# A change to a kernel

A Trainium2 kernel in Tile for eight cores. Each change is traced through the code before it is run; then its result is given, and at the end why.

## The inputs

From the reference program:

~~~python
kernel_name = 'mk_audio_tower_d1_tok_audfeat256_r4_b3420e'
~~~

The reference program's inputs, by name, type and shape, before any split over the cores:

~~~text
x: bfloat16 [64, 256, 128]
L0_tok_filt: bfloat16 [8, 128]
L0_tok_W_k: bfloat16 [1024, 64]
L0_tok_b_k: bfloat16 [64]
L0_attn_x_mix: bfloat16 [6, 64]
L0_attn_W_r: bfloat16 [64, 64]
L0_attn_W_k: bfloat16 [64, 64]
L0_attn_W_v: bfloat16 [64, 64]
L0_attn_W_o: bfloat16 [64, 64]
L0_attn_A_w: bfloat16 [64, 64]
L0_attn_B_w: bfloat16 [64, 64]
L0_attn_b_w: bfloat16 [64]
L0_attn_A_a: bfloat16 [64, 64]
L0_attn_B_a: bfloat16 [64, 64]
L0_attn_b_a: bfloat16 [64]
L0_attn_A_g: bfloat16 [64, 128]
L0_attn_B_g: bfloat16 [128, 64]
L0_attn_k_k: bfloat16 [64]
L0_attn_k_a: bfloat16 [64]
L0_attn_r_k: bfloat16 [64]
L0_attn_gn_w: bfloat16 [64]
L0_attn_gn_b: bfloat16 [64]
L0_ffn_gamma: bfloat16 [64]
L0_ffn_beta: bfloat16 [64]
L0_ffn_Wr: bfloat16 [64, 8]
L0_ffn_br: bfloat16 [8]
L0_ffn_W1: bfloat16 [8, 64, 128]
L0_ffn_b1: bfloat16 [8, 128]
L0_ffn_W2: bfloat16 [8, 128, 64]
L0_ffn_b2: bfloat16 [8, 64]
~~~

## The kernel

This version passes the check below.

~~~python
import numpy as np
import ml_dtypes
import concourse.bass as bass
from concourse import mybir
F32 = mybir.dt.float32
F16 = mybir.dt.float16
BF16 = mybir.dt.bfloat16
I32 = mybir.dt.int32
U16 = mybir.dt.uint16
ACT = mybir.ActivationFunctionType
OP = mybir.AluOpType
DECAY_SCALE = -0.6065306597126334
KSH = 56.0 * float(np.log(2.0))
NLEV = 7
def _bc(ap, dim, n):
    shape = list(ap.shape)
    shape[dim] = n
    return ap.broadcast_to(shape)
def input_shard_spec():
    return {"x": (("core_a", "core_b", "hbm"), None, None)}
def _consts():
    i = np.arange(128)
    ident = np.eye(128)
    half = (i[:, None] // 64) == (i[None, :] // 64)
    cblk = np.eye(128) - half / 64.0
    tri = (i[:, None] <= i[None, :]) * 1.0
    avg2 = np.zeros((128, 2))
    avg2[:64, 0] = 1 / 64.0
    avg2[64:, 1] = 1 / 64.0
    ones = np.full((128, 128), 1 / 128.0)
    blk = half * 1.0
    c64 = np.eye(64) - 1 / 64.0
    cdup = np.tile(c64, (2, 2))
    idup = np.tile(np.eye(64), (2, 2))
    d8 = (i[:, None] // 8 == np.arange(8)[None, :]) * 1.0
    pack = np.concatenate([ident, cblk, tri, ones, blk, cdup, idup, avg2, d8], axis=1).astype(np.float16)
    strict = (i[:, None] < i[None, :]) * 1
    incl = (i[:, None] <= i[None, :]) * 1
    maskA = np.concatenate([strict, incl, strict, incl], axis=1).astype(np.uint16)
    lev = []
    for n in range(NLEV):
        s = 1 << n
        j = np.array([c for c in range(128) if (c // s) % 2 == 0])
        m = ((i[:, None] // (2 * s)) == (j[None, :] // (2 * s))) & ((i[:, None] // s) % 2 == 1)
        lev.append(m.astype(np.uint16))
    masks = np.concatenate([maskA] + lev, axis=1)
    return pack, masks
def kernel(tc, ins, outs):
    nc = tc.nc
    out = outs[0]
    pack, masks = _consts()
    c_pack = nc.inline_tensor(pack, name="cpack")
    c_id = nc.inline_tensor(np.eye(128).astype(ml_dtypes.bfloat16), name="cid")
    c_mask = nc.inline_tensor(masks, name="cmask")
    c_fill = nc.inline_tensor(np.tile(np.eye(128), (1, 8)).astype(np.float16), name="cfill")
    A = lambda n: ins["L0_attn_" + n]
    Fn = lambda n: ins["L0_ffn_" + n]
    x = ins["x"]
    SHARE = {"he0": ("big", 2), "he1": ("big", 2)}
    for a, b in (("og", "t1"), ("amt", "sgt"), ("r16", "tw"), ("sqo", "sqk"), ("sqh", "sqk"), ("h2s", "asb"), ("yg", "tw"), ("repa", "rep"),
                 ("repo", "rep"), ("reph", "rep"), ("gt6", "gt"), ("gt7", "gt"), ("svb", "gt"), ("sq", "sqk"), ("repk", "sgt")):
        SHARE[a] = (b, 1)
    for e in range(8):
        for hh in range(2):
            SHARE[f"zs{hh}{e}"] = ("zs", 5)
    ZP = ((2, 0, 2, 0), (0, 0, 0, 2))
    with tc.sbuf_pool(name="const", bufs=1) as cp, tc.sbuf_pool(name="work", bufs=1) as work, tc.psum_pool(
        name="ps0", bufs=3
    ) as pp0, tc.psum_pool(name="ps1", bufs=3) as pp1, tc.psum_pool(name="ps2", bufs=2) as pp2:
        pools = [pp0, pp1, pp2]
        def psq(q, shape, dt=F32):
            return pools[q].tile(shape, dt, name=f"ps{q}", tag=f"ps{q}")
        def ctile(shape, dt, name):
            return cp.tile(shape, dt, name=name)
        xtok = [ctile([128, 2, 4, 128], BF16, f"xtok{q}") for q in range(2)]
        def xload(q, eng):
            for hh in range(2):
                eng.dma_start(
                    out=xtok[q][:, hh], in_=x[4 * hh + 2 * q : 4 * hh + 2 * q + 2, :, :].flatten().rearrange("(p f) -> p f", p=128)
                )
        identb = ctile([128, 128], BF16, "identb")
        wk = ctile([128, 8, 64], BF16, "wk")
        filt = ctile([8, 128], BF16, "filt")
        cpk = ctile([128, pack.shape[1]], F16, "cpk")
        NBIG = 7
        ident, cblk, tri, ones128, blkc, cdup, idup = (cpk[:, 128 * k : 128 * k + 128] for k in range(NBIG))
        avg2f = cpk[:, 128 * NBIG : 128 * NBIG + 2]
        d8 = cpk[0:64, 128 * NBIG + 2 : 128 * NBIG + 10]
        wall = ctile([64, 8, 64], BF16, "wall")
        aat = ctile([64, 64], BF16, "aat")
        ba = ctile([64, 64], BF16, "ba")
        bsrc = ctile([64, 5, 64], BF16, "bsrc")
        mk = ctile([128, 512 + 64 * NLEV], U16, "mk")
        xload(0, nc.sync)
        nc.scalar.dma_start(out=identb[:], in_=c_id[:, :])
        nc.scalar.dma_start(out=filt[:], in_=ins["L0_tok_filt"][:, :])
        nc.scalar.dma_start(out=wk[:], in_=ins["L0_tok_W_k"][:, :].rearrange("(f d) k -> d f k", f=8))
        xload(1, nc.sync)
        nc.sync.dma_start(out=cpk[:], in_=c_pack[:, :])
        nc.sync.dma_start(out=aat[:], in_=A("A_a")[:, :])
        nc.sync.dma_start(out=ba[:], in_=A("B_a")[:, :])
        nc.sync.dma_start(out=wall[:, 1], in_=A("A_w")[:, :])
        nc.sync.dma_start(out=wall[:, 2], in_=A("W_k")[:, :])
        nc.sync.dma_start(out=wall[:, 0], in_=A("W_r")[:, :])
        nc.sync.dma_start(out=wall[:, 3], in_=A("W_v")[:, :])
        nc.sync.dma_start(out=bsrc[:, 0], in_=A("B_w")[:, :])
        nc.sync.dma_start(out=mk[:], in_=c_mask[:, :])
        nc.sync.dma_start(out=wall[:, 6:8], in_=A("A_g")[:, :].rearrange("k (g m) -> k g m", g=2))
        nc.sync.dma_start(out=bsrc[:, 1:3], in_=A("B_g")[:, :].rearrange("(g k) m -> k g m", g=2))
        nc.sync.dma_start(out=bsrc[:, 3], in_=A("W_o")[:, :])
        NA = 9
        vrowa = ctile([NA, 128], BF16, "vrowa")
        vb = lambda ap: _bc(ap.unsqueeze(1), 1, 2)
        mix = A("x_mix")
        nc.gpsimd.dma_start(out=vrowa[0:5, :], in_=vb(mix[0:5, :]))
        nc.gpsimd.dma_start(out=vrowa[5:6, :], in_=vb(mix[3:4, :]))
        nc.gpsimd.dma_start(out=vrowa[6:8, :], in_=vb(_bc(mix[5:6, :], 0, 2)))
        nc.gpsimd.dma_start(out=vrowa[8:9, :], in_=vb(ins["L0_tok_b_k"][:].unsqueeze(0)))
        VN = [A("b_a"), A("k_k"), A("k_a"), A("r_k"), A("gn_w"), A("gn_b"), Fn("gamma"), Fn("beta")]
        NV = len(VN)
        vrow = ctile([NV, 128], BF16, "vrow")
        for k, v in enumerate(VN):
            nc.gpsimd.dma_start(out=vrow[k : k + 1, :], in_=vb(v[:].unsqueeze(0)))
        V_BA, V_KK, V_KA, V_RK, V_GW, V_GB, V_GAM, V_BET = range(NV)
        bwrow = ctile([128, 128], BF16, "bwrow")
        nc.gpsimd.dma_start(out=bwrow[:], in_=_bc(_bc(A("b_w")[:].unsqueeze(0).unsqueeze(1), 0, 128), 1, 2))
        w1 = ctile([128, 8, 128], BF16, "w1")
        w2 = ctile([128, 8, 64], BF16, "w2")
        b1r = ctile([8, 128], BF16, "b1r")
        w1bd = ctile([128, 2, 8, 128], F16, "w1bd")
        wr = ctile([128, 8], BF16, "wr")
        brb = ctile([128, 8], BF16, "brb")
        b2r = ctile([64, 64], BF16, "b2r")
        xT = [ctile([128, 2, 520], BF16, f"xT{q}") for q in range(2)]
        Asb = [work.tile([128, 4, 8, 128], F16, name=f"Asb{q}", tag=f"big_{q}", bufs=2) for q in range(2)]
        Esb = [[[ctile([128, 4, 128], F16, f"Esb{q}{hh}_{n}") for n in range(NLEV)] for hh in range(2)] for q in range(2)]
        XX = [[ctile([128, 1152], F16, f"XX{q}{hh}") for hh in range(2)] for q in range(2)]
        S0 = [ctile([128, 2, 128], BF16, f"S0{q}") for q in range(2)]
        E2 = [ctile([128, 4, 130], BF16, f"E2{q}") for q in range(2)]
        hs = [ctile([128, 2, 258], F16, f"hs{q}") for q in range(2)]
        hcp = [ctile([128, 512], F16, f"hcp{q}") for q in range(2)]
        xnb = [ctile([128, 512], F16, f"xn{q}") for q in range(2)]
        ygs_ = [ctile([128, 512], F16, f"ygs{q}") for q in range(2)]
        c2 = lambda t: t[:, 0:496].rearrange("p (a b) -> p a b", a=2)
        ysb = [[ctile([128, 4, 64], BF16, f"ysb{q}{hh}") for hh in range(2)] for q in range(2)]
        wbd = ctile([128, 2, 8, 128], F16, "wbd")
        bd = ctile([128, 5, 128], F16, "bd")
        kc = ctile([128, 2], F32, "kc")
        dum = work.tile([128, 512], F16, name="dum", tag="ygb_1", bufs=1)
        nc.vector.memset(dum[:], 0.0)
        nc.vector.memset(xT[0][:, :, 512:520], 0.0)
        nc.vector.memset(xT[1][:, :, 512:520], 0.0)
        nc.vector.memset(kc[:, 0:1], KSH)
        nc.vector.memset(kc[:, 1:2], -KSH)
        for q in range(2):
            nc.vector.memset(hs[q][:, :, 0:1], 0.0)
        act0 = ctile([128, 1], F32, "act0")
        nc.scalar.activation(act0[:], kc[:, 0:1], ACT.Tanh)
        nc.vector.memset(wbd[:], 0.0)
        nc.vector.memset(bd[:], 0.0)
        def fill(q, n):
            for hh in range(2):
                if n < 0:
                    nc.sync.dma_start(out=XX[q][hh][:, 0:1024], in_=c_fill[:, :])
                else:
                    nc.sync.dma_start(out=Esb[q][hh][n][:], in_=c_fill[:, 0:512].rearrange("p (k i) -> p k i", k=4))
        def warm(n):
            wp = psq(2, [128, 512])
            for _ in range(n):
                nc.tensor.matmul(wp[:], lhsT=dum[:, 0:128], rhs=dum[:], start=True, stop=True)
        filtT = ctile([128, 8], BF16, "filtT")
        wc = ctile([128, 8, 64], F16, "wc")
        def xtrans(q):
            tps = []
            for hh in range(2):
                tp = psq(q, [128, 4, 128], BF16)
                for j in range(4):
                    nc.tensor.transpose(tp[:, j], xtok[q][:, hh, j], identb[:])
                tps.append(tp)
            return tps
        def xcopy(q, tps, engs):
            for hh in range(2):
                dst = xT[q][:, hh, 0:512].rearrange("d (p j) -> d j p", j=4)
                (nc.vector.tensor_copy if engs[hh] == "v" else nc.scalar.copy)(dst, tps[hh][:])
        def wtq(q, shape, dt, name):
            tag, n = SHARE.get(name, (name, 1))
            return work.tile(shape, dt, name=f"{name}_{q}", tag=f"{tag}_{q}", bufs=n)
        reps = {}
        def rs_stats(q, sq, nm):
            st = psq(q, [128, 4, 2])
            for c in range(4):
                nc.tensor.matmul(st[:, c], lhsT=sq[:, 128 * c : 128 * c + 128], rhs=avg2f, start=True, stop=True)
            return st
        def rs_steps(q, st, scale, eps, op, nm, wide=False):
            xx = wtq(q, [128, 8], F32, "nx" + nm)
            yy = wtq(q, [128, 8], F32, "ny" + nm)
            tt = wtq(q, [128, 8], F32, "nt" + nm)
            uu = wtq(q, [128, 8], F32, "nu" + nm)
            rep = wtq(q, [128, 8], F32 if wide else F16, "rp" + nm)
            reps[q, nm] = rep
            V = nc.vector
            return [
                lambda: V.tensor_scalar(xx[:], st[:].rearrange("p a b -> p (a b)"), scale, eps, OP.mult, op),
                lambda: V.tensor_scalar(yy[:].bitcast(I32), xx[:].bitcast(I32), -0.5, 1597463007.0, OP.mult, OP.add),
                lambda: V.tensor_mul(tt[:], yy[:], yy[:]),
                lambda: V.tensor_mul(tt[:], tt[:], xx[:]),
                lambda: V.tensor_scalar(uu[:], tt[:], 0.375, -1.25, OP.mult, OP.add),
                lambda: V.tensor_mul(uu[:], uu[:], tt[:]),
                lambda: V.scalar_tensor_tensor(rep[:], uu[:], 1.875, yy[:], OP.add, OP.mult),
            ]
        def rs_bcast(q, nm, wide=False):
            rep = reps[q, nm]
            bc = psq(q, [128, 512])
            for c in range(4):
                for k in range(2):
                    nc.tensor.matmul(
                        bc[64 * k : 64 * k + 64, 128 * c : 128 * c + 128], lhsT=_bc(rep[:, 2 * c + k : 2 * c + k + 1], 1, 64),
                        rhs=ident32[:] if wide else ident, start=True, stop=True,
                    )
            return bc
        vec8 = ctile([128, NA], F32, "vec8")
        h_ = [work.tile([128, 512], F16, name=f"h_{q}", tag=f"h_{q}", bufs=1) for q in range(2)]
        aaT = ctile([64, 64], BF16, "aaT")
        vcab = ctile([64, 2, 64], F16, "vcab")
        rm = ctile([64, 2], F32, "rm")
        wm = ctile([64, 2, 8, 64], F16, "wm")
        vec = ctile([128, NV], F32, "vec")
        nkk = ctile([128, 4], F32, "nkk")
        col = lambda k: vec[:, k : k + 1]
        bsf = ctile([64, 4, 64], F16, "bsf")
        rkbd = ctile([128, 128], F16, "rkbd")
        ident32 = ctile([128, 128], F32, "ident32")
        def conv_mm(q, hp, lo, hi):
            for k in range(lo, hi):
                f, hh = divmod(k, 2)
                nc.tensor.matmul(
                    hp[64 * hh : 64 * hh + 64], lhsT=wc[:, f], rhs=xT[q][:, hh, f : f + 512],
                    start=(f == 0), stop=(f == 7),
                )
        def relu(q, hp):
            nc.scalar.activation(h_[q][:], hp[:], ACT.Relu, bias=vec8[:, 8:9])
            nc.gpsimd.tensor_copy(c2(hcp[q]), h_[q][:].rearrange("p (a b) -> p a b", a=2)[:, :, 0:248])
        def center(q):
            hc = psq(q, [128, 512])
            nc.tensor.matmul(hc[:], lhsT=cblk, rhs=h_[q][:], start=True, stop=True)
            sq = wtq(q, [128, 512], BF16, "sq")
            nc.scalar.activation(sq[:], hc[:], ACT.Square)
            return sq
        def hsmul(q, bc):
            nc.vector.tensor_tensor(
                out=hs[q][:, :, 1:257], in0=h_[q][:].rearrange("p (a b) -> p a b", a=2),
                in1=bc[:].rearrange("p (a b) -> p a b", a=2), op=OP.mult,
            )
        def wmul(lo, hi, src):
            nc.vector.tensor_tensor(
                out=wm[:, 1, lo:hi], in0=src, in1=_bc(vec8[0:64, lo:hi].unsqueeze(2), 2, 64), op=OP.mult
            )
            nc.vector.tensor_sub(wm[:, 0, lo:hi], src, wm[:, 1, lo:hi])
        def wprod(d, lo, hi):
            wps = psq(2, [128, hi - lo, 64])
            nc.tensor.matmul(
                wps[:].rearrange("p a b -> p (a b)"), lhsT=cdup[0:64],
                rhs=wm[:, d, lo:hi].rearrange("p a b -> p (a b)"), start=True, stop=True,
            )
            return wps
        def wstore(d, lo, hi, wps):
            nc.scalar.copy(wbd[0:64, d, lo:hi, 0:64], wps[0:64])
            nc.scalar.copy(wbd[64:128, d, lo:hi, 64:128], wps[64:128])
        P = [{}, {}]
        def proj_q(q, k, pq):
            pr = psq(pq, [128, 2, 256])
            nc.tensor.matmul(pr[:], lhsT=wbd[:, 0, k], rhs=hs[q][:, :, 1:257], start=True, stop=False)
            nc.tensor.matmul(pr[:], lhsT=wbd[:, 1, k], rhs=hs[q][:, :, 0:256], start=False, stop=True)
            return pr[:].rearrange("p a b -> p (a b)")
        def pairs_q(q, m, hh, pq):
            sl = slice(64 * hh, 64 * hh + 64)
            am = psq(pq, [128, 4, 128])
            src = P[q]["bt"] if m < 2 else P[q]["kt"]
            ar = P[q]["ar"]
            for c in range(2):
                for p in range(2):
                    cg = 2 * p + c
                    nc.tensor.matmul(
                        am[:, 2 * c + p], lhsT=src[sl, 128 * cg : 128 * cg + 128], rhs=ar[sl, cg, m % 2],
                        start=True, stop=True,
                    )
            msk = _bc(mk[:, 128 * m : 128 * m + 128].unsqueeze(1), 1, 4)
            if m % 2 == 0:
                nc.vector.copy_predicated(Asb[q][:, m, 4 * hh : 4 * hh + 4], msk, am[:])
                return
            amt = wtq(q, [128, 4, 128], F32, "amt")
            nc.scalar.copy(amt[:], am[:])
            nc.gpsimd.affine_select(
                out=Asb[q][:, m, 4 * hh : 4 * hh + 4], in_=amt[:], pattern=[[0, 4], [1, 128]], compare_op=OP.is_ge,
                fill=0.0, base=0, channel_multiplier=-1,
            )
        v4 = lambda t: t.rearrange("p (a b) -> p a b", a=4)
        def s_w(q):
            pw = proj_q(q, 1, q)
            tw = P[q]["tw"] = wtq(q, [128, 512], F16, "tw")
            nc.scalar.activation(tw[:], pw, ACT.Tanh)
        def s_k(q):
            pk = proj_q(q, 2, q)
            sqk = P[q]["sqk"] = wtq(q, [128, 512], BF16, "sqk")
            nc.scalar.activation(sqk[:], pk, ACT.Square, scale=col(V_KK))
            P[q]["pk"] = pk
        def s_ksb(q):
            ksb = P[q]["ksb"] = wtq(q, [128, 512], F16, "ksb")
            nc.scalar.copy(ksb[:], P[q]["pk"])
        def s_p2(q):
            tw = P[q]["tw"]
            p2 = psq(q, [128, 4, 128])
            for c in range(4):
                nc.tensor.matmul(p2[:, c], lhsT=tw[:, 128 * c : 128 * c + 128], rhs=bd[:, 0], start=True, stop=False)
                nc.tensor.matmul(p2[:, c], lhsT=ones128, rhs=bwrow[:], start=False, stop=True)
            sgt = P[q]["sgt"] = wtq(q, [128, 4, 128], F32, "sgt")
            nc.scalar.activation(sgt[:], p2[:], ACT.Tanh, scale=0.5)
        def s_sg(q):
            sg = P[q]["sg"] = wtq(q, [128, 4, 128], F16, "sg")
            nc.vector.tensor_scalar(sg[:], P[q]["sgt"][:], 0.5, 0.5, OP.mult, OP.add)
            cum = P[q]["cum"] = psq(q, [128, 4, 128])
            for c in range(4):
                nc.tensor.matmul(cum[:, c], lhsT=sg[:, c], rhs=tri, start=True, stop=True)
        def s_exp(q):
            cum = P[q]["cum"]
            E3 = P[q]["E3"] = wtq(q, [128, 512], BF16, "E3")
            nc.scalar.activation(
                E3[:], cum[:].rearrange("p a b -> p (a b)"), ACT.Exp, bias=kc[:, 1:2], scale=-DECAY_SCALE
            )
            nc.scalar.activation(E2[q][:, :, 1:129], cum[:], ACT.Exp, bias=kc[:, 0:1], scale=DECAY_SCALE)
        def s_a(q):
            pa = proj_q(q, 4, q)
            ath = wtq(q, [128, 512], F16, "ath")
            nc.scalar.activation(ath[:], pa, ACT.Tanh, bias=nkk[:, 3:4], scale=0.5)
            asb = P[q]["asb"] = wtq(q, [128, 512], F16, "asb")
            nc.gpsimd.tensor_scalar(asb[:], ath[:], -0.5, -0.5, OP.mult, OP.add)
            t1 = P[q]["t1"] = wtq(q, [128, 512], F16, "t1")
            nc.gpsimd.tensor_scalar(t1[:], ath[:], nkk[:, 2:3], nkk[:, 1:2], OP.mult, OP.add)
        def s_st(q):
            st = rs_stats(q, P[q]["sqk"], "k")
            P[q]["nk"] = rs_steps(q, st, 64.0, 1e-24, OP.max, "k", wide=True)
        def s_nk(q, lo, hi):
            for f in P[q]["nk"][lo:hi]:
                f()
        def s_bck(q):
            P[q]["bck"] = rs_bcast(q, "k", True)
        def s_kf(q):
            kf = P[q]["kf"] = wtq(q, [128, 512], F16, "kf")
            nc.vector.tensor_mul(kf[:], P[q]["ksb"][:], P[q]["t1"][:])
        def s_kkn(q):
            D = P[q]
            kkn = D["kkn"] = wtq(q, [128, 512], F16, "kkn")
            nc.vector.scalar_tensor_tensor(kkn[:], D["ksb"][:], nkk[:, 0:1], D["bck"][:], OP.mult, OP.mult)
            aab = wtq(q, [128, 512], F16, "aab")
            nc.vector.tensor_mul(aab[:], kkn[:], D["asb"][:])
            bt = D["bt"] = wtq(q, [128, 512], BF16, "bt")
            nc.vector.tensor_mul(bt[:], aab[:], D["E3"][:])
            ar = D["ar"] = wtq(q, [128, 4, 2, 128], BF16, "ar")
            nc.vector.tensor_mul(ar[:, :, 0], v4(kkn[:]), E2[q][:, :, 0:128])
        def s_kt(q):
            kt = P[q]["kt"] = wtq(q, [128, 512], BF16, "kt")
            nc.vector.tensor_mul(kt[:], P[q]["kf"][:], P[q]["E3"][:])
        def s_ar1(q):
            D = P[q]
            pr = proj_q(q, 0, 2)
            r16 = wtq(q, [128, 512], F16, "r16")
            nc.scalar.copy(r16[:], pr)
            nc.vector.tensor_mul(D["ar"][:, :, 1], v4(r16[:]), E2[q][:, :, 1:129])
            rk = D["rk"] = wtq(q, [128, 512], F16, "rk")
            nc.gpsimd.tensor_mul(rk[:], r16[:], D["kf"][:])
        for q in range(2):
            nc.gpsimd.memset(Asb[q][:, 0].bitcast(F32), 0.0)
            nc.gpsimd.memset(S0[q][:], 0.0)
            nc.gpsimd.memset(E2[q][:, :, 0:1], 2.0**56)
        ET = mybir.EngineType
        with tc.manual_schedule(engines={ET.PE, ET.Activation, ET.DVE}):
            warm(5)
            tp0 = xtrans(0)
            xcopy(0, tp0, "vs")
            warm(2)
            fps = psq(1, [128, 8], BF16)
            nc.tensor.transpose(fps[:], filt[:], identb[0:8, 0:8])
            nc.vector.tensor_copy(filtT[:], fps[:])
            nc.vector.tensor_tensor(out=wc[:], in0=wk[:], in1=_bc(filtT[:].unsqueeze(2), 2, 64), op=OP.mult)
            tp1 = xtrans(1)
            xcopy(1, tp1, "vs")
            hp0 = psq(0, [128, 512])
            conv_mm(0, hp0, 0, 16)
            vps8 = psq(2, [128, NA], BF16)
            nc.tensor.transpose(vps8[:], vrowa[:], identb[0:NA, 0:NA])
            nc.vector.tensor_copy(vec8[:], vps8[:])
            relu(0, hp0)
            hp1 = psq(1, [128, 512])
            conv_mm(1, hp1, 0, 2)
            aps = psq(2, [64, 64], BF16)
            nc.tensor.transpose(aps[:], aat[:], identb[0:64, 0:64])
            nc.vector.tensor_copy(aaT[:], aps[:])
            conv_mm(1, hp1, 2, 6)
            abps = psq(2, [64, 64])
            nc.tensor.matmul(abps[:], lhsT=aaT[:], rhs=ba[:], start=True, stop=True)
            nc.vector.tensor_copy(vcab[:, 1], abps[:])
            sq0 = center(0)
            wmul(0, 4, wall[:, 0:4])
            conv_mm(1, hp1, 6, 10)
            st0 = rs_stats(0, sq0, "a")
            stp = rs_steps(0, st0, 1.0, 1e-5, OP.add, "a")
            wmul(4, 5, vcab[:, 1:2])
            w0 = wprod(0, 0, 5)
            w1_ = wprod(1, 0, 5)
            for f in stp:
                f()
            conv_mm(1, hp1, 10, 16)
            wstore(0, 0, 5, w0)
            bc0 = rs_bcast(0, "a")
            hsmul(0, bc0)
            wstore(1, 0, 5, w1_)
            relu(1, hp1)
            bps_ = psq(2, [128, 64])
            nc.tensor.matmul(bps_[:], lhsT=idup[0:64], rhs=bsrc[:, 0], start=True, stop=True)
            nc.vector.tensor_copy(bd[0:64, 0, 0:64], bps_[0:64])
            nc.vector.tensor_copy(bd[64:128, 0, 64:128], bps_[64:128])
            vps = psq(2, [128, NV], BF16)
            nc.tensor.transpose(vps[:], vrow[:], identb[0:NV, 0:NV])
            nc.vector.tensor_copy(vec[:], vps[:])
            nc.vector.tensor_scalar(nkk[:, 0:1], col(V_KK), -1.0, None, OP.mult)
            nc.vector.tensor_scalar(nkk[:, 1:2], col(V_KA), -0.5, 1.0, OP.mult, OP.add)
            nc.vector.tensor_scalar(nkk[:, 2:3], col(V_KA), 0.5, None, OP.mult)
            nc.vector.tensor_scalar(nkk[:, 3:4], col(V_BA), 0.5, None, OP.mult)
            s_w(0)
            nc.vector.tensor_copy(ident32[:], ident)
            sq1 = center(1)
            s_k(0)
            s_p2(0)
            st1 = rs_stats(1, sq1, "a")
            stp1 = rs_steps(1, st1, 1.0, 1e-5, OP.add, "a")
            s_ksb(0)
            s_st(0)
            s_a(0)
            for f in stp1[0:3]:
                f()
            s_nk(0, 0, 1)
            stp1[3]()
            s_nk(0, 1, 2)
            stp1[4]()
            s_nk(0, 2, 3)
            stp1[5]()
            s_nk(0, 3, 4)
            stp1[6]()
            bc1 = rs_bcast(1, "a")
            s_nk(0, 4, 5)
            s_sg(0)
            s_nk(0, 5, 7)
            s_exp(0)
            hsmul(1, bc1)
            nc.vector.reduce_sum(rm[:, 0:1], wall[:, 3], axis=mybir.AxisListType.X)
            nc.vector.tensor_scalar(rm[:, 0:1], rm[:, 0:1], -1.0 / 64, None, OP.mult)
            nc.vector.tensor_scalar(vcab[:, 0], wall[:, 3], rm[:, 0:1], None, OP.add)
            wmul(5, 6, vcab[:, 0:1])
            wmul(6, 8, wall[:, 6:8])
            s_w(1)
            s_bck(0)
            s_k(1)
            s_kf(0)
            s_kkn(0)
            s_p2(1)
            s_st(1)
            pairs_q(0, 0, 0, 0)
            s_nk(1, 0, 1)
            pairs_q(0, 0, 1, 0)
            s_a(1)
            s_nk(1, 1, 2)
            s_sg(1)
            w0 = wprod(0, 5, 8)
            w1_ = wprod(1, 5, 8)
            s_nk(1, 2, 5)
            s_exp(1)
            s_ksb(1)
            s_nk(1, 5, 7)
            s_bck(1)
            wstore(0, 5, 8, w0)
            wstore(1, 5, 8, w1_)
            s_kf(1)
            s_kkn(1)
            pairs_q(1, 0, 0, 1)
            pairs_q(1, 0, 1, 1)
        nc.gpsimd.tensor_scalar(rkbd[:], blkc, col(V_RK), 0.0, OP.mult, OP.add)
        def gprep():
            nc.vector.reduce_sum(rm[:, 1:2], bsrc[:, 3], axis=mybir.AxisListType.X)
            nc.vector.tensor_scalar(rm[:, 1:2], rm[:, 1:2], -1.0 / 64, None, OP.mult)
            nc.vector.tensor_copy(bsf[:, 0:3], bsrc[:, 1:4])
            nc.vector.tensor_scalar(bsf[:, 3], bsrc[:, 3], rm[:, 1:2], None, OP.add)
            bps4 = psq(2, [128, 4, 64])
            nc.tensor.matmul(
                bps4[:].rearrange("p a b -> p (a b)"), lhsT=idup[0:64], rhs=bsf[:].rearrange("p a b -> p (a b)"),
                start=True, stop=True,
            )
            nc.vector.tensor_copy(bd[0:64, 1:5, 0:64], bps4[0:64])
            nc.scalar.copy(bd[64:128, 1:5, 64:128], bps4[64:128])
        for n in range(-1, NLEV):
            for q in range(2):
                fill(q, n)
        for q in range(2):
            for m in (2,):
                nc.gpsimd.memset(Asb[q][:, m].bitcast(F32), 0.0)
        for hh in range(2):
            sl = slice(64 * hh, 64 * hh + 64)
            nc.gpsimd.dma_start(out=w1[sl], in_=Fn("W1")[:, :, :].rearrange("e d h -> d e h"))
            nc.gpsimd.dma_start(out=wr[sl], in_=Fn("Wr")[:, :])
            nc.gpsimd.memset(w1bd[64 - 64 * hh : 128 - 64 * hh, hh], 0.0)
        nc.gpsimd.dma_start(out=w2[:], in_=Fn("W2")[:, :, :].rearrange("e h d -> h e d"))
        nc.gpsimd.dma_start(out=b1r[:], in_=Fn("b1")[:, :])
        nc.gpsimd.dma_start(out=brb[:], in_=_bc(Fn("br")[:].unsqueeze(0), 0, 128))
        nc.gpsimd.dma_start(out=b2r[:], in_=_bc(Fn("b2")[:, :].unsqueeze(0), 0, 8))
        for q in range(2):
            for t in (hcp[q], xnb[q], ygs_[q]):
                nc.gpsimd.memset(t[:, 496:512], 0.0)
        ffn = []
        def ffn_prep():
            for hh in range(2):
                sl = slice(64 * hh, 64 * hh + 64)
                nc.gpsimd.tensor_scalar(w1bd[sl, hh], w1[sl], vec[sl, V_GAM : V_GAM + 1], 0.0, OP.mult, OP.add)
            betb = ctile([128, 1], BF16, "betb")
            nc.vector.tensor_copy(betb[:], col(V_BET))
            bps = psq(2, [128, 8])
            for e in range(8):
                nc.tensor.matmul(bps[:, e : e + 1], lhsT=w1[0:64, e], rhs=betb[0:64], start=True, stop=True)
            b1ps = psq(2, [128, 8], BF16)
            nc.tensor.transpose(b1ps[:], b1r[:], identb[0:8, 0:8])
            b1s = ctile([128, 8], F32, "b1s")
            nc.vector.tensor_copy(b1s[:], b1ps[:])
            b1c = ctile([128, 8], F32, "b1c")
            nc.vector.tensor_tensor(out=b1c[:], in0=bps[:], in1=b1s[:], op=OP.add)
            betf = ctile([64, 128], BF16, "betf")
            nc.vector.tensor_copy(betf[:], _bc(betb[0:64], 1, 128))
            rps = psq(2, [128, 8])
            nc.tensor.matmul(rps[:], lhsT=betf[:], rhs=wr[0:64], start=True, stop=True)
            brc = ctile([128, 8], F32, "brc")
            nc.vector.tensor_tensor(out=brc[:], in0=rps[:], in1=brb[:], op=OP.add)
            wrbd = ctile([128, 2, 8], F16, "wrbd")
            nc.gpsimd.memset(wrbd[:], 0.0)
            for hh in range(2):
                sl = slice(64 * hh, 64 * hh + 64)
                nc.gpsimd.tensor_scalar(wrbd[sl, hh], wr[sl], vec[sl, V_GAM : V_GAM + 1], 0.0, OP.mult, OP.add)
            b2p = ctile([64, 8, 64], F16, "b2p")
            nc.gpsimd.tensor_tensor(
                out=b2p[:], in0=_bc(b2r[:].unsqueeze(1), 1, 8), in1=_bc(d8.unsqueeze(2), 2, 64), op=OP.mult
            )
            ffn.append((b1c, brc, wrbd, b2p))
        def pewarm(dst, src, n):
            for _ in range(n):
                nc.tensor.matmul(dst, lhsT=ident, rhs=src, start=True, stop=True)
        WOG, WYG, WHS = (2, 2), (3, 0), (3, 0)
        def stream(q):
            def ps(shape, dt=F32):
                return psq(q, shape, dt)
            def wt(shape, dt, name):
                tag, n = SHARE.get(name, (name, 1))
                return work.tile(shape, dt, name=f"{name}_{q}", tag=f"{tag}_{q}", bufs=n)
            def rsqrt_bc(sq, scale, eps, op, nm, wide=False):
                f = rs_stats(q, sq, nm)
                for step in rs_steps(q, f, scale, eps, op, nm, wide):
                    step()
                return rs_bcast(q, nm, wide)
            h = h_[q]
            proj = lambda k, pq=q: proj_q(q, k, pq)
            ksb, kf, bt, kt, ar, pr = (P[q].get(n) for n in ("ksb", "kf", "bt", "kt", "ar", "pr"))
            def pairs(m, hh, pq):
                pairs_q(q, m, hh, pq)
            side = sidework(q, proj, pairs)
            aux = {}
            def level(n, hh):
                s = 1 << n
                X = XX[q][hh]
                hv = lambda t, two: t.rearrange("p (a two s) -> p a two s", two=2, s=s)[:, :, two]
                pe = ps([128, 256])
                xh = hv(X[:, 0:512], 0)
                ns = 64 // s
                for b in range(4):
                    nc.tensor.matmul(
                        pe[:, 64 * b : 64 * b + 64], lhsT=Asb[q][:, 0, 4 * hh + b], rhs=xh[:, ns * b : ns * b + ns],
                        start=True, stop=True,
                    )
                E = Esb[q][hh][n][:].rearrange("p k i -> p (k i)")
                msk = _bc(mk[:, 512 + 64 * n : 576 + 64 * n].unsqueeze(1), 1, 4)
                eh = hv(E, 0)
                e4 = Esb[q][hh][n][:].rearrange("p k (a two s) -> p k a two s", two=2, s=s)[:, :, :, 0]
                nc.vector.copy_predicated(
                    e4, msk.rearrange("p k (a s) -> p k a s", s=s), pe[:].rearrange("p (k a s) -> p k a s", k=4, s=s)
                )
                last = n == NLEV - 1
                pxt = ps([128, 2, 256])
                xth = hv(X[:, 512:1024], 1)
                if not last:
                    for b in range(4):
                        nc.tensor.matmul(
                            pxt[:, 0, 64 * b : 64 * b + 64], lhsT=X[:, 512 + 128 * b : 640 + 128 * b],
                            rhs=eh[:, ns * b : ns * b + ns], start=True, stop=True,
                        )
                for b in range(4):
                    nc.tensor.matmul(
                        pxt[:, 1, 64 * b : 64 * b + 64], lhsT=E[:, 128 * b : 128 * b + 128],
                        rhs=xth[:, ns * b : ns * b + ns], start=True, stop=True,
                    )
                if last:
                    nc.scalar.copy(xth, pxt[:, 1].rearrange("p (a s) -> p a s", s=s))
                else:
                    w = X[:, 0 : 2 * (512 + s)].rearrange("p (w z) -> p w z", w=2)[:, :, 0:512]
                    w = w.rearrange("p w (a two s) -> p w a two s", two=2, s=s)[:, :, :, 0]
                    nc.scalar.copy(w, pxt[:].rearrange("p w (a s) -> p w a s", s=s))
            for n in range(NLEV):
                for hh in range(2):
                    level(n, hh)
                for _ in range(2):
                    aux.update(next(side, {}))
                yield
            for d in side:
                aux.update(d)
            Vt, ygb, ggw = aux["Vt"], aux["ygb"], aux["ggw"]
            bk, rsb0 = aux["bk"], aux["rsb0"]
            op_ = ps([128, 4, 128])
            for c in range(2):
                if c == 1:
                    rp = ps([128, 4, 64])
                    for p in range(2):
                        nc.tensor.matmul(
                            rp[:, 2 * p : 2 * p + 2].rearrange("p a b -> p (a b)"), lhsT=ar[:, 2 * p + c, 0], rhs=S0[q][:, p],
                            start=True, stop=True,
                        )
                        for hh in range(2):
                            nc.tensor.matmul(
                                rp[:, 2 * p + hh], lhsT=Asb[q][:, 2, 4 * hh + 2 * c + p],
                                rhs=Vt[:, 2 * p + c, 64 * hh : 64 * hh + 64], start=False, stop=True, skip_group_check=True,
                            )
                    rsb = wt([128, 4, 64], F16, "rsb1")
                    (nc.vector.tensor_copy if q else nc.scalar.copy)(rsb[:], rp[:])
                else:
                    rsb = rsb0
                up = ps([128, 4, 64])
                for p in range(2):
                    for hh in range(2):
                        b = hh * 4 + c * 2 + p
                        nc.tensor.matmul(up[:, 2 * p + hh], lhsT=XX[q][hh][:, 512 + 128 * (b % 4) : 640 + 128 * (b % 4)], rhs=rsb[:, 2 * p + hh], start=True, stop=True)
                un = wt([128, 4, 64], F16, f"un{c}")
                (nc.vector.tensor_copy if q else nc.scalar.copy)(un[:], up[:])
                if c == 0:
                    sp = ps([128, 2, 64])
                    for p in range(2):
                        for hh in range(2):
                            sl = slice(64 * hh, 64 * hh + 64)
                            nc.tensor.matmul(sp[sl, p], lhsT=bk[:, 2 * p, sl], rhs=un[:, 2 * p + hh], start=True, stop=False)
                            nc.tensor.matmul(sp[sl, p], lhsT=bk[:, 2 * p + 1, sl], rhs=Vt[:, 2 * p, sl], start=False, stop=True)
                    for hh in range(2):
                        sl = slice(64 * hh, 64 * hh + 64)
                        e2l = _bc(E2[q][sl].rearrange("k (p c) t -> k p c t", c=2)[:, :, 0, 128:129], 2, 64)
                        nc.vector.scalar_tensor_tensor(S0[q][sl, :, sl], sp[sl], 2.0**-56, e2l, OP.mult, OP.mult)
                for p in range(2):
                    cg = 2 * p + c
                    for hh in range(2):
                        b = hh * 4 + c * 2 + p
                        sl = slice(64 * hh, 64 * hh + 64)
                        nc.tensor.matmul(op_[sl, cg], lhsT=un[:, 2 * p + hh], rhs=Asb[q][:, 1, b], start=True, stop=False)
                        nc.tensor.matmul(op_[sl, cg], lhsT=Vt[:, cg, sl], rhs=Asb[q][:, 3, b], start=False, stop=True)
                    if c == 1:
                        nc.tensor.matmul(
                            op_[:, cg], lhsT=S0[q][:, p], rhs=ar[:, cg, 1], start=False, stop=True, skip_group_check=True
                        )
                yield
            opf = op_[:].rearrange("p a b -> p (a b)")
            sqo = wt([128, 512], BF16, "sqo")
            nc.scalar.activation(sqo[:], opf, ACT.Square)
            og = wt([128, 512], F16, "og")
            nc.vector.tensor_mul(og[:], opf, ggw[:])
            st_o = rs_stats(q, sqo, "o")
            pewarm(opf, og[:], WOG[q])
            for step in rs_steps(q, st_o, 1.0, 64e-5, OP.add, "o"):
                step()
            bco = rs_bcast(q, "o")
            yg = wt([128, 512], F16, "yg")
            nc.vector.tensor_mul(yg[:], og[:], bco[:])
            v2 = lambda t: t.rearrange("p (a b) -> p a b", a=2)[:, :, 0:248]
            nc.gpsimd.tensor_add(c2(ygs_[q]), v2(yg[:]), v2(ygb[:]))
            yield
            h2 = ps([128, 512])
            nc.tensor.matmul(h2[:], lhsT=cblk, rhs=h[:], start=True, stop=False)
            nc.tensor.matmul(h2[:], lhsT=bd[:, 4], rhs=ygb[:], start=False, stop=False)
            nc.tensor.matmul(h2[:], lhsT=bd[:, 4], rhs=yg[:], start=False, stop=True)
            pewarm(bco[:], yg[:], WYG[q])
            sqh = wt([128, 512], BF16, "sqh")
            nc.scalar.activation(sqh[:], h2[:], ACT.Square)
            h2s = wt([128, 512], F16, "h2s")
            nc.scalar.copy(h2s[:], h2[:])
            st_h = rs_stats(q, sqh, "h")
            pewarm(bco[:], h2s[:], WHS[q])
            for step in rs_steps(q, st_h, 256.0 * (1.0 + 1e-5), 256e-10, OP.add, "h"):
                step()
            bch = rs_bcast(q, "h")
            nc.vector.scalar_tensor_tensor(c2(xnb[q]), v2(h2s[:]), 16.0, v2(bch[:]), OP.mult, OP.mult)
            yield
            b1c, brc, wrbd, b2p = ffn[0]
            xnf, hcf, ygf = xnb[q][:], hcp[q][:], ygs_[q][:]
            def tok(ap, j):
                return ap.rearrange("k (t j) -> k t j", j=4)[:, :, j]
            NT = 128
            heb = {}
            ypb = {}
            def z1(hh, es):
                if hh not in heb:
                    heb[hh] = wt([128, 8, 512], BF16, f"he{hh}")
                sl = slice(64 * hh, 64 * hh + 64)
                for e in es:
                    zp = ps([128, 512])
                    nc.tensor.matmul(zp[:], lhsT=w1bd[:, hh, e], rhs=xnf, start=True, stop=True)
                    nc.scalar.activation(heb[hh][:, e], zp[:], ACT.Gelu, bias=b1c[:, e : e + 1])
            z1(0, (0, 1))
            lp = ps([NT, 8, 8])
            for hh in range(2):
                for j in range(4):
                    nc.tensor.matmul(lp[:, 4 * hh + j], lhsT=tok(xnf, j), rhs=wrbd[:, hh], start=True, stop=True)
            lg = wt([NT, 8, 8], F32, "lg")
            nc.vector.tensor_tensor(out=lg[:], in0=lp[:], in1=_bc(brc[0:NT].unsqueeze(1), 1, 8), op=OP.add)
            top = wt([NT, 8, 8], F32, "top")
            for k in range(8):
                nc.vector.max(top[:, k], lg[:, k])
            z1(0, (2, 3))
            dlt = wt([NT, 8], F32, "dlt")
            nc.vector.tensor_sub(dlt[:], top[:, :, 1], top[:, :, 0])
            th = wt([NT, 8], F32, "th")
            nc.scalar.activation(th[:], dlt[:], ACT.Tanh, scale=0.5)
            yield
            ww2 = wt([NT, 8], F32, "ww2")
            nc.vector.tensor_scalar(ww2[:], th[:], 0.5, 0.5, OP.mult, OP.add)
            g1 = wt([NT, 8, 8], F32, "g1")
            g2 = wt([NT, 8, 8], F32, "g2")
            wf = wt([NT, 8, 8], F32, "wf")
            wf16 = wt([NT, 8, 8], F16, "wf16")
            b8 = lambda ap: _bc(ap, 2, 8)
            nc.vector.tensor_tensor(out=g1[:], in0=lg[:], in1=b8(top[:, :, 0:1]), op=OP.is_ge)
            nc.vector.tensor_tensor(out=g2[:], in0=lg[:], in1=b8(top[:, :, 1:2]), op=OP.is_ge)
            nc.vector.tensor_tensor(out=g1[:], in0=g1[:], in1=b8(th[:].unsqueeze(2)), op=OP.mult)
            nc.vector.tensor_tensor(out=g1[:], in0=b8(ww2[:].unsqueeze(2)), in1=g1[:], op=OP.subtract)
            nc.vector.tensor_tensor(out=wf[:], in0=g1[:], in1=g2[:], op=OP.mult)
            nc.gpsimd.tensor_copy(wf16[:], wf[:])
            z1(0, (4, 5))
            yield
            z1(0, (6, 7))
            yield
            wtp = ps([64, NT], F16)
            nc.tensor.transpose(wtp[:], wf16[:].rearrange("p a b -> p (a b)"), ident[0:NT, 0:NT])
            wT = wt([64, NT], F16, "wT")
            nc.vector.tensor_copy(wT[:], wtp[:])
            ytb = {}
            def yinit(hh):
                yt = ytb[hh] = psq(2, [NT, 4, 64])
                sl = slice(64 * hh, 64 * hh + 64)
                nc.tensor.matmul(
                    yt[:].rearrange("p a b -> p (a b)"), lhsT=wT[:],
                    rhs=b2p[:, 4 * hh : 4 * hh + 4].rearrange("p a b -> p (a b)"), start=True, stop=True,
                )
                for j in range(4):
                    for lhsT, rhs in ((tok(hcf, j), ident[:, sl]), (tok(ygf, j), bd[:, 3, sl])):
                        nc.tensor.matmul(yt[:, j], lhsT=lhsT, rhs=rhs, start=False, stop=True, skip_group_check=True)
            def z2(hh, e):
                zz = psq(ZP[q][e % 4], [NT, 4, 64])
                for j in range(4):
                    nc.tensor.matmul(zz[:, j], lhsT=tok(heb[hh][:, e], j), rhs=w2[:, e], start=True, stop=True)
                zs = wt([NT, 4, 64], F16, f"zs{hh}{e}")
                nc.vector.tensor_tensor(
                    out=zs[:], in0=zz[:], in1=_bc(wf[:, 4 * hh : 4 * hh + 4, e : e + 1], 2, 64), op=OP.mult
                )
                nc.tensor.matmul(
                    ytb[hh][:].rearrange("p a b -> p (a b)"), lhsT=ident[0:NT, 0:NT],
                    rhs=zs[:].rearrange("p a b -> p (a b)"), start=False, stop=True, skip_group_check=True,
                )
            z1(1, (0, 1, 2))
            yinit(0)
            for e in range(8):
                z2(0, e)
                if e % 2:
                    z1(1, (3 + e // 2,))
            nc.vector.tensor_copy(ysb[q][0][0:NT], ytb[0][:])
            z1(1, (7,))
            yield
            yinit(1)
            for e in range(8):
                z2(1, e)
            nc.vector.tensor_copy(ysb[q][1][0:NT], ytb[1][:])
            yield
        def sidework(q, proj_, pairs):
            def ps(shape, dt=F32):
                return psq(2, shape, dt)
            def wt(shape, dt, name):
                tag, n = SHARE.get(name, (name, 1))
                return work.tile(shape, dt, name=f"{name}_{q}", tag=f"{tag}_{q}", bufs=n)
            def proj(k):
                return proj_(k, 2)
            s_kt(q)
            bt, kt = P[q]["bt"], P[q]["kt"]
            pvt = ps([128, 4, 128])
            for c in range(4):
                p, cc = divmod(c, 2)
                o = 128 * cc
                nc.tensor.matmul(pvt[:, c], lhsT=hs[q][:, p, 1 + o : 129 + o], rhs=wbd[:, 0, 5], start=True, stop=False)
                nc.tensor.matmul(pvt[:, c], lhsT=hs[q][:, p, o : 128 + o], rhs=wbd[:, 1, 5], start=False, stop=True)
            Vt = wt([128, 4, 128], F16, "Vt")
            nc.scalar.copy(Vt[:], pvt[:])
            yield {"Vt": Vt}
            pairs(2, 0, 2)
            yield {}
            pairs(2, 1, 2)
            yield {}
            tb = ps([128, 4, 128], BF16)
            for p in range(2):
                o = 256 * p
                nc.tensor.transpose(tb[:, 2 * p], bt[:, o : o + 128], identb[:])
                nc.tensor.transpose(tb[:, 2 * p + 1], kt[:, o : o + 128], identb[:])
            bk = wt([128, 4, 128], BF16, "bk")
            nc.scalar.copy(bk[:], tb[:])
            yield {"bk": bk}
            rp = ps([128, 4, 64])
            for p in range(2):
                for hh in range(2):
                    nc.tensor.matmul(
                        rp[:, 2 * p + hh], lhsT=Asb[q][:, 2, 4 * hh + p], rhs=Vt[:, 2 * p, 64 * hh : 64 * hh + 64],
                        start=True, stop=True,
                    )
            rsb = wt([128, 4, 64], F16, "rsb0")
            nc.scalar.copy(rsb[:], rp[:])
            s_ar1(q)
            rk = P[q]["rk"]
            yield {"rsb0": rsb}
            pairs(1, 0, 2)
            yield {}
            pairs(1, 1, 2)
            yield {}
            pairs(3, 0, 2)
            yield {}
            pairs(3, 1, 2)
            yield {}
            gl = []
            for k in (6, 7):
                pg = proj(k)
                gt = wt([128, 512], F16, f"gt{k}")
                nc.scalar.activation(gt[:], pg, ACT.Tanh, scale=0.5)
                gs = wt([128, 512], F16, f"gs{k}")
                nc.gpsimd.tensor_scalar(gs[:], gt[:], 0.5, 0.5, OP.mult, OP.add)
                gl.append(gs)
                yield {}
            gp = ps([128, 512])
            nc.tensor.matmul(gp[:], lhsT=bd[:, 1], rhs=gl[0][:], start=True, stop=False)
            nc.tensor.matmul(gp[:], lhsT=bd[:, 2], rhs=gl[1][:], start=False, stop=True)
            gsb = wt([128, 512], F16, "gsb")
            nc.scalar.copy(gsb[:], gp[:])
            ggw = wt([128, 512], F16, "ggw")
            nc.gpsimd.tensor_scalar(ggw[:], gsb[:], col(V_GW), 0.0, OP.mult, OP.add)
            yield {"ggw": ggw}
            pv = proj(3)
            vsb = wt([128, 512], F16, "vsb")
            nc.scalar.copy(vsb[:], pv)
            yield {}
            sps = ps([128, 512])
            nc.tensor.matmul(sps[:], lhsT=rkbd[:], rhs=rk[:], start=True, stop=True)
            sv = wt([128, 512], F16, "sv")
            nc.vector.tensor_mul(sv[:], sps[:], vsb[:])
            svb = wt([128, 512], F16, "svb")
            nc.gpsimd.tensor_scalar(svb[:], sv[:], 1.0, col(V_GB), OP.mult, OP.add)
            ygb = wt([128, 512], F16, "ygb")
            nc.gpsimd.tensor_mul(ygb[:], svb[:], gsb[:])
            yield {"ygb": ygb}
        live = [stream(0), stream(1)]
        def run(q, n):
            for _ in range(n):
                if next(live[q], None) is not None:
                    pass
        run(0,4)
        gprep()
        ffn_prep()
        run(0,7)
        run(1,11)
        run(0,100)
        run(1,100)
        every = [[ctile([128, 8, 256], BF16, f"every{q}{hh}") for hh in range(2)] for q in range(2)]
        ov = out[:, :, :].rearrange("(r g s) t c -> g r (s t c)", r=8, g=4).rearrange("g r (p f) -> g p r f", p=124)
        order = [(0, 0), (0, 1), (1, 0), (1, 1)]
        with tc.collective(
            replica_groups=[list(range(8))], shared_outs=[every[q][hh][:] for q, hh in order], sems=4
        ) as cc:
            for k, (q, hh) in enumerate(order):
                cc.remote_dma_broadcast_einops(
                    every[q][hh][:], ysb[q][hh][:].rearrange("p j c -> p (j c)"), remote_sem=cc.sems[k],
                    repeat="R p f -> S p R f",
                )
            for k, (q, hh) in enumerate(order):
                cc.wait_inc(cc.sems[k], 16, acquire=[every[q][hh][:]])
        for k, (q, hh) in enumerate(order):
            eng = (nc.sync, nc.scalar)[k % 2]
            eng.dma_start(out=ov[2 * hh + q], in_=every[q][hh][0:124])
~~~

## The check

Each version is built for the chip and then run in the instruction-level simulator with its race detector on. The run must end, and the outputs must be finite and agree with the reference within bounds. A version can fail by a data race, a semaphore race, a deadlock, NaN or inf, wrong values, a read of memory that it has not written, or a refusal by the build. The simulator fills memory that was never written with NaN and refuses most reads of bytes that still belong to an earlier tile. Tile gives a tile its slot at its first write; tiles of one tag take their slots in the order in which the code first writes them, while other ready work may be reordered; a deadlock over slots is found when the kernel is built.

## Change 1, to the kernel above

~~~diff
--- before.py
+++ after.py
@@ -549,7 +549,7 @@
         def pewarm(dst, src, n):
             for _ in range(n):
                 nc.tensor.matmul(dst, lhsT=ident, rhs=src, start=True, stop=True)
-        WOG, WYG, WHS = (2, 2), (3, 0), (3, 0)
+        WOG, WYG, WHS = (2, 2), (3, 0), (3, 4)
         def stream(q):
             def ps(shape, dt=F32):
                 return psq(q, shape, dt)
@@ -711,6 +711,22 @@
                     zp = ps([128, 512])
                     nc.tensor.matmul(zp[:], lhsT=w1bd[:, hh, e], rhs=xnf, start=True, stop=True)
                     nc.scalar.activation(heb[hh][:, e], zp[:], ACT.Gelu, bias=b1c[:, e : e + 1])
+            ytb = {}
+            def yinit(hh):
+                yt = ytb[hh] = psq(2, [NT, 4, 64])
+                sl = slice(64 * hh, 64 * hh + 64)
+                nc.tensor.matmul(
+                    yt[:].rearrange("p a b -> p (a b)"), lhsT=w1bd[64:128, 0, 0], rhs=hcf[64:128, 0:256], start=True, stop=True
+                )
+                for j in range(4):
+                    for lhsT, rhs in ((tok(hcf, j), ident[:, sl]), (tok(ygf, j), bd[:, 3, sl])):
+                        nc.tensor.matmul(yt[:, j], lhsT=lhsT, rhs=rhs, start=False, stop=True, skip_group_check=True)
+            def ybias(hh):
+                nc.tensor.matmul(
+                    ytb[hh][:].rearrange("p a b -> p (a b)"), lhsT=wT[:],
+                    rhs=b2p[:, 4 * hh : 4 * hh + 4].rearrange("p a b -> p (a b)"), start=False, stop=True,
+                    skip_group_check=True,
+                )
             z1(0, (0, 1))
             lp = ps([NT, 8, 8])
             for hh in range(2):
@@ -722,6 +738,7 @@
             for k in range(8):
                 nc.vector.max(top[:, k], lg[:, k])
             z1(0, (2, 3))
+            yinit(0)
             dlt = wt([NT, 8], F32, "dlt")
             nc.vector.tensor_sub(dlt[:], top[:, :, 1], top[:, :, 0])
             th = wt([NT, 8], F32, "th")
@@ -748,17 +765,6 @@
             nc.tensor.transpose(wtp[:], wf16[:].rearrange("p a b -> p (a b)"), ident[0:NT, 0:NT])
             wT = wt([64, NT], F16, "wT")
             nc.vector.tensor_copy(wT[:], wtp[:])
-            ytb = {}
-            def yinit(hh):
-                yt = ytb[hh] = psq(2, [NT, 4, 64])
-                sl = slice(64 * hh, 64 * hh + 64)
-                nc.tensor.matmul(
-                    yt[:].rearrange("p a b -> p (a b)"), lhsT=wT[:],
-                    rhs=b2p[:, 4 * hh : 4 * hh + 4].rearrange("p a b -> p (a b)"), start=True, stop=True,
-                )
-                for j in range(4):
-                    for lhsT, rhs in ((tok(hcf, j), ident[:, sl]), (tok(ygf, j), bd[:, 3, sl])):
-                        nc.tensor.matmul(yt[:, j], lhsT=lhsT, rhs=rhs, start=False, stop=True, skip_group_check=True)
             def z2(hh, e):
                 zz = psq(ZP[q][e % 4], [NT, 4, 64])
                 for j in range(4):
@@ -772,15 +778,17 @@
                     rhs=zs[:].rearrange("p a b -> p (a b)"), start=False, stop=True, skip_group_check=True,
                 )
             z1(1, (0, 1, 2))
-            yinit(0)
             for e in range(8):
                 z2(0, e)
+                if e == 3:
+                    ybias(0)
                 if e % 2:
                     z1(1, (3 + e // 2,))
             nc.vector.tensor_copy(ysb[q][0][0:NT], ytb[0][:])
             z1(1, (7,))
             yield
             yinit(1)
+            ybias(1)
             for e in range(8):
                 z2(1, e)
             nc.vector.tensor_copy(ysb[q][1][0:NT], ytb[1][:])
~~~

### Trace

**Step 1. The hunks.**
- `WHS = (3, 0)` becomes `(3, 4)`. Stream 1 gains four `pewarm(bco[:], h2s[:], ...)` matmuls, touching a `ps1` bank and the `h2s` bytes (tag `asb_1`).
- `ytb` and `yinit` move up beside `z1`. Their opening matmul now uses `w1bd[64:128, 0, 0]` and `hcf[64:128, 0:256]`. A new `ybias` adds the `wT`/`b2p` product with `start=False`.
- `yinit(0)` is issued after `z1(0, (2, 3))`, on a `ps2` slot.
- The old definitions go.
- The old `yinit(0)` call goes. `ybias(0)` comes after `z2(0, 3)`, and `ybias(1)` after `yinit(1)`.

**Step 2. The pewarm on stream 1.** In code order the `ps1` tiles are `st_o`, `bco`, `h2`, `st_h`, `bch`, with bufs=3. Does a longer life for `bco` block `bch`? At `pewarm` the live tiles are `bco`, `h2` and `st_h`, which is three slots. `st_h` gets its slot before the pewarm and after `st_o` is released by `rs_steps`. `bch` needs one slot: `h2` is done after `sqh` and `h2s`, `st_h` after the first step of `rs_steps`, and `bco` after the four matmuls. None of those waits on `bch`, so no cycle forms.

The four matmuls write `bco` after `nc.vector.tensor_mul(yg[:], og[:], bco[:])` has read it. That write-after-read is tracked by Tile, and nobody reads `bco` afterwards. The operands are `ident` (F16, [128,128]) and `h2s` (F16, [128,512]): 512 fp32 columns, one bank. `h2s` is written by `nc.scalar.copy(h2s[:], h2[:])` just above. Stream 0 already does the same with three.

**Step 3. Is the zero operand really zero?** The bias term used to open the group; now a product must give exact zeros. The memset `nc.gpsimd.memset(w1bd[64 - 64 * hh : 128 - 64 * hh, hh], 0.0)` at hh=0 covers partitions 64:128 of index 0; at hh=1 it covers 0:64 of index 1. `ffn_prep` writes `w1bd[sl, hh]`: 0:64 of index 0 and 64:128 of index 1. So `w1bd[64:128, 0, 0]` stays zero. The shape is [64, 128], so K=64 and M=128.

**Step 4. Can the moving operand hold NaN?** Zero times NaN would poison the bank. `hcf` is `hcp[q][:]`. `relu` writes `c2(hcp[q])`, columns 0:496, from `h_[q]` columns 0:248 and 256:504. The tail 496:512 is memset. The read is columns 0:256 on partitions 64:128, all inside the first write and finite after Relu. N=256 matches the flattened [4, 64] output. Both operands are F16, and both start at partition 64.

**Step 5. Accumulation bits.** `start=True` clears the whole 2 KiB bank's bits on the written quadrants, then sets those for 256 columns on all 128 partitions. The Trainium skill's PSUM page states this. The tile is padded to a bank, so no other open group loses its bits. The eight matmuls of `yinit` (j=0..3, two each), `ybias`, and each `z2` identity matmul use `start=False`, so each adds. Moving the bias after e=3 changes only the summation order. The sum for hh=0 is 0 + h + yg + four zs + bias + four zs. For hh=1 the bias comes before e=0. Both are complete before the copies to `ysb`, since `ybias(0)` at e==3 is inside the loop.

**Step 6. Names.** `ybias` refers to `wT`, assigned later in the same generator. It is a closure cell, and both calls come after `nc.vector.tensor_copy(wT[:], wtp[:])`. `hcf`, `ygf`, `tok`, `NT` and `b2p` are set before `yinit(0)`. `ygs_` is filled by `tensor_add` before the eleventh yield. `bd[:, 3]` comes from `gprep`, called after `run(0,4)`. All written in time.

**Step 7. Slots of `ps2`, bufs=2.** Does the early `ytb[0]` starve anyone? Eleven yields are 7 levels, 2 chunks, the output step and the normalisation. Both streams have passed these before `run(0,100)`, so all `sidework` tiles of `ps2` come earlier in code order. From there stream 0 runs alone to its end. After `yinit(0)`, its `ps2` requests are z2 at e=0, 2, 4, 6, one slot recycled as each `zs` is computed. `z1`, `lp` and `wtp` are in `ps0`. `ytb[1]` takes a slot when e=6's tile or `ytb[0]` goes. Stream 1 asks only at e=3 and 7, plus its two `yt`. The order of first writes within the tag is the same as before: yt, zz..., yt, zz.... Nothing holding the second slot waits for a later `ps2` tile, and `ybias(0)` needs only `wT`, which goes through `ps0` or `ps1`.

**Step 8. Row tiles in one bank.** The new opener uses rows 64:128, and `ybias` uses rows 0:64, in the same bank. The PSUM page warns that two TensorE writes from different row tiles of one tiling mode into one bank collide, and Tile gives queue order only. Can these two be in flight together? Between them stand eight K=128 matmuls of `yinit`, all writing that bank; for hh=0 four `z2` identity matmuls as well. The writes to one tile keep their order. A K=128 matmul occupies all row groups, so it shares rows 64:128 with the opener and rows 0:63 with `ybias`, and is not a disjoint row tile of the same mode. Matmuls start and complete in program order. The old opener at rows 0:64 likewise met a full-row successor, but at row offset 0; offset 64 beside full rows in one bank is new. By the page's wording it is not the colliding case, though the skill gives no measurement for mixed tiling modes, which leaves a residue of doubt.

**Step 9. Release of old data.** `ytb[0]` spans several yields, but only PE writes it until the DVE copy to `ysb`, which depends on all of them. The DVE read and the PE writes of that bank are serialised by Tile. The `zs` ring is unaltered.

**Step 10. Weighing.** No fault follows from steps 2 to 9. The riskiest new access is the opener on rows 64:128; its data is closed by the hh=0 memset of `w1bd`, and its bank neighbours by the full-row matmuls of `yinit`. The forecast is a pass, with a bank collision as the leftover risk.

Verdict before the run: it passes the check (chance of passing: 77 in 100).

### Result

The version failed with a data race.

~~~text
concourse.bass_interp.WorkerRaceCondition: Worker process crashed during simulation: 1 (exit code 1), 2 (exit code 1), 3 (exit code 1), 4 (exit code 1), 5 (exit code 1), 6 (exit code 1), 7 (exit code 1), 8 (exit code 1)
Worker 1 raised bass_rust.PsumBankConflict: PSUM bank conflict (core 0): PE WRITE(ps2_1787) and the earlier PE WRITE(ps2_1787) both use PSUM bank 6, partitions 0-31, and nothing orders them: the earlier instruction is PE instruction #1576 and engine PE is only synchronized with PE instructions through #1566. PSUM collision: two Tensor Engine matmuls from different row tiles (stationary operands at SBUF partitions 64 and 0, tiling mode 64x128) write the same PSUM bank quadrant (partitions 0-127 and 0-127) without ordering. The PE array runs different row tiles of one tiling mode concurrently; o [cut]
Prior Instruction I-1788 :  PE Matmult out=[dt.float32@ps2_1787_set:[[256, 128], [1, 256]]] in=[dt.float16@hcp0_204_set+32768:[[512, 64], [1, 256]], dt.float16@w1bd_158_set+131072:[[2048, 64], [1, 128]]] start_tensor_calc=True stop_tensor_calc=True tile_size=(64, 128) tile_position=(64, 0) ldweights=False  layer=timed_kernel
Current Instruction I-1797 :  PE Matmult out=[dt.float32@ps2_1787_set:[[256, 128], [1, 256]]] in=[dt.float16@b2p_904_set+256:[[512, 64], [1, 256]], dt.float16@wT_0_1694_set:[[128, 64], [1, 128]]] start_tensor_calc=False stop_tensor_calc=True tile_size=(64, 128) tile_position=(0, 0) ldweights=False  layer=timed_kernel
Prior Instruction Traceback:
File "kernel.py", line 887, in kernel
run(0,100)
File "kernel.py", line 880, in run
if next(live[q], None) is not None:
File "kernel.py", line 790, in stream
yinit(1)
File "kernel.py", line 718, in yinit
nc.tensor.ma
~~~

## Trying a fix

Step 8 raised this hazard but dismissed it. PE instruction #1576, I-1788, is the opener in `yinit(1)` of stream 0: its operands are `w1bd` and `hcp0`, at tile position (64, 0). I-1797 is `ybias(1)`, on `wT` and `b2p` (offset 256 = 4 * 64), at (0, 0). Both use mode 64x128 and write `ps2_1787` in bank 6. Only eight K=128 matmuls stand between them; PE is synchronized with its own instructions only through #1566, and queue order does not order two row tiles. The change's `lhsT=w1bd[64:128, 0, 0]` set it off. The half-row writers of one `yt` must share a row tile. `wT` and `b2p` lie at partition 0, so the opener has to move: `w1bd[0:64, 1, 0]` is zero as well. `yinit` serves both halves. The message is cut after "concurrently; o".

~~~diff
--- before.py
+++ after.py
@@ -717,5 +717,5 @@
                 sl = slice(64 * hh, 64 * hh + 64)
                 nc.tensor.matmul(
-                    yt[:].rearrange("p a b -> p (a b)"), lhsT=w1bd[64:128, 0, 0], rhs=hcf[64:128, 0:256], start=True, stop=True
+                    yt[:].rearrange("p a b -> p (a b)"), lhsT=w1bd[0:64, 1, 0], rhs=hcf[0:64, 0:256], start=True, stop=True
                 )
                 for j in range(4):
~~~

Opener and bias now both sit at tile position (0, 0), so no two row tiles of one mode meet in the bank. The hh=1 memset zeroes `w1bd[0:64, 1]`, and `ffn_prep` writes index 1 only on partitions 64:128. `hcf[0:64, 0:256]` is finite after `relu`; shapes and slots are unchanged. The remaining risk is a second fault in the later `z2` or stream 1 work, which the first run may not have reached. Chance of passing: 92 in 100.

The patched version passed the check.

The pass confirms that one row tile for the opener and `ybias` satisfies the check; the patched version was not run on a chip. The patch cures the fault, adds no wait and keeps the early `yinit(0)` and the late bias. "must share a row tile" is too strong: a wait between the two, or a full-row opener with a zero operand, would also do. The `(3, 4)` pewarm passed only together with the rest.

## Why change 1 failed

The message gives the deciding rule: the array runs different row tiles of one tiling mode concurrently. The PSUM page likewise leaves their synchronization to software. Before the change the `wT` matmul was itself the opener and the only 64-row writer of that tile, so no second row tile existed.

Chip harm is not shown here: the page reports error 1004 or wrong sums for two TensorE writes from different row tiles into one bank and quadrant, but this pair, with full-row matmuls between its two writes, ran only in the simulator.

The trace in hindsight. Step 8 found the right pair and closed it wrongly: "By the page's wording it is not the colliding case". It let full-row matmuls order the two 64-row ones, resting on program-order start and completion. The PSUM page does state that order, yet still asks software to synchronize different row tiles.

The code showed the exposed case before the run. Four `z2` calls precede `ybias(0)`; their identity matmuls need `zs`, which DVE computes from `zz` matmuls issued after the opener. That likely orders the pair for `hh=0`. Between `yinit(1)` and `ybias(1)` there is no such round trip. Step 8 mentioned the extra `z2` matmuls but not the DVE wait.

Step 10's "No fault follows from steps 2 to 9" falls with it, though it kept a bank collision as the leftover risk. Steps 3 to 5 hold on the zero operand, the finite data and the sums; the slot count in step 7 also stands. The patched version needs the same zero and finiteness arguments for the other half of `w1bd` and `hcf`.

To carry over. When a change adds or moves a matmul that uses only part of the array's rows, compare the row tiles of every matmul that writes the same quadrant of that bank, and look for a semaphore wait that covers the earlier matmul, or an explicit drain, between differing tiles of one mode; intervening full-row matmuls did not count in this check.
